# Two gated feed-forward phases around ELU linear attention with a memory

A Trainium2 kernel in raw Bass for eight cores, and a series of changes to it. Each change is traced through the code, then its result is given.

The kernel processes 4096 tokens in eight blocks of 512 through four phases: P normalizes the input, A and C run coupled feed-forward cycles, and B runs linear attention with an ELU feature map, a running state and a memory read. Each engine has its own program, and all of them are ordered only by semaphores. The tensor engine takes the eight PSUM banks in strict rotation: `take` waits for `bank_free` of the previous use, the last matmul of a group raises `bank_full`, and the scalar or vector engine that drains the bank raises `bank_free`. From phase A on, token tiles live in four slots of `xr`, and transposed blocks live in two halves of `xt`. The sync queue refills both after waiting on store, normalize and bank signals.

## The inputs

The reference program's inputs, by name, type and shape, before any split over the cores:

~~~text
L0_attn_hidden_states: float32 [8, 4096, 1024]
L0_attn_w_q: float32 [1024, 1024]
L0_attn_w_k: float32 [1024, 1024]
L0_attn_w_v: float32 [1024, 1024]
L0_attn_w_o: float32 [1024, 1024]
L0_attn_gate: float32 [1]
L0_attn_memory: float32 [1024, 1024]
L0_attn_memory_norm: float32 [1024]
L0_ffn_cn_w1: float32 [1024, 1024]
L0_ffn_cn_b1: float32 [1024]
L0_ffn_cn_w2: float32 [1024, 512]
L0_ffn_cn_b2: float32 [512]
L0_ffn_cn_w3: float32 [512, 256]
L0_ffn_cn_b3: float32 [256]
L0_ffn_cn_w4: float32 [256, 1]
L0_ffn_cn_b4: float32 [1]
L0_ffn_gc_w1: float32 [1024, 512]
L0_ffn_gc_b1: float32 [512]
L0_ffn_gc_w2: float32 [512, 256]
L0_ffn_gc_b2: float32 [256]
L0_ffn_gc_w3: float32 [256, 1]
L0_ffn_gc_b3: float32 [1]
L0_ffn_adaptive_range: float32 [1]
~~~

## The kernel

This version passes the check below. Parts that the changes do not touch are left out, as marked.

~~~python
import numpy as np
from contextlib import ExitStack
import concourse.bass as bass
import concourse.mybir as mybir
from concourse.bass_utils import run_bass_kernel_spmd
F32 = mybir.dt.float32
BF16 = mybir.dt.bfloat16
AF = mybir.ActivationFunctionType
ALU = mybir.AluOpType
AX = mybir.AxisListType
D = 1024
SEQ = 4096
DT = 8
T = 512
NB = SEQ // T
NTT = 4
LN_EPS = 1e-5
EPS = 1e-6
P_B1, P_B2, P_B3, P_GB1, P_GB2, P_MN, P_W4, P_GW3 = 0, 8, 12, 14, 18, 20, 28, 30
P_GATE, P_B4, P_GB3, P_AR, P_N = 32, 33, 34, 35, 36
K_TILES = (0, 1, 6, 7)
U_TILES = (2, 3, 4, 5)
V_TILES = (0, 1, 6, 7)
NG = 24
FILL = [(2, 2, 5), (2, 2, 5), (3, 3, 0)]
FILL_FIRST = [(0, 0, 0), (2, 2, 5), (2, 3, 0)]
FOLD_ONLY = [(1, 1, 3), (1, 1, 3), (3, 3, 0)]
FOLD_MORE = [(3, 2, 0), (3, 2, 0), (3, 3, 0)]
VALUES = [(1, 1, 1), (1, 1, 1), (1, 1, 0)]
AHEAD = {"A": [2, 3, 4, None, 5, 6, 7, None], "C": [1, 2, 3, 4, 5, 6, 7, None]}
SLOT = {"A": [0, 1, 2, 0, 1, 0, 1, 0], "C": [0, 1, 0, 1, 0, 1, 0, 1]}
FOLD_V, FOLD_M = 3, 5
P_UV = {**{4 + i: (0, i) for i in range(8)}, **{12 + i: (1, i) for i in range(5)},
        18: (1, 5), 19: (1, 6), 20: (1, 7), 24: (2, 0), 25: (2, 1)}
P_L2, P_L3, P_L4 = 17, 19, 20
P_SUMS = {4 * b + 7: b for b in range(2, NB - 1)}
P_LAST = 10
QK_ORDER = ["qk"] + ["kq"] * (NB - 1)
def qk_index(which, b, et):
    return 16 * b + 8 * QK_ORDER[b].index(which) + et
def qk_key(n):
    return "QK", QK_ORDER[n // 16][n % 16 // 8], n // 16, n % 8
def part(table, k, place, first=0):
    first += sum(sum(f) for f in table[:k]) + sum(table[k][:place])
    return range(first, first + table[k][place])
# ... lines 46 to 60 left out
    def __init__(self, sem, counts, final):
        self.sem = sem
        self.counts = counts
        self.final = final
        self.n = 0
    def up(self, key, by=1):
        self.n += by
        self.counts[key] = self.n
        return self.sem, by
    def at(self, key):
        if self.final:
            return self.sem, self.counts[key]
        return self.sem, self.counts.get(key, 1)
    def now(self):
        return self.sem, self.n
class Banks:
    def __init__(self, slots, final):
        self.slots = slots
        self.final = final
        self.n = 0
    def take(self, key):
        self.slots[key] = (self.n % 8, self.n // 8)
        self.n += 1
        return self.slots[key]
    def at(self, key):
        if self.final:
            return self.slots[key]
        return self.slots.get(key, (0, 0))
def build_program():
    plan = {}
    emit(plan, False)
    return emit(plan, True)
def emit(plan, final):
# ... lines 94 to 96 left out
    def din(name, shape):
        return nc.dram_tensor(name, shape, F32, kind="ExternalInput").ap()
# ... lines 99 to 110 left out
    out = nc.dram_tensor("out", [SEQ, D], F32, kind="ExternalOutput").ap()
    xn1_d = nc.dram_tensor("xn1_d", [NB, T, D], BF16, kind="Internal").ap()
    xn2_d = nc.dram_tensor("xn2_d", [NB, T, D], BF16, kind="Internal").ap()
    xn3_d = nc.dram_tensor("xn3_d", [NB, T, D], BF16, kind="Internal").ap()
    sk_d = nc.dram_tensor("sk_d", [NB - 1, D, T], BF16, kind="Internal").ap()
    x1_d = nc.dram_tensor("x1_d", [SEQ, D], F32, kind="Internal").ap()
    x2_d = nc.dram_tensor("x2_d", [SEQ, D], F32, kind="Internal").ap()
    top = [1152]
    def sb(name, shape, dt, off=None):
        n = int(np.prod(shape[1:])) * (4 if dt == F32 else 2)
        if off is None:
            off = top[0]
            top[0] += -(-n // 32) * 32
        return nc.alloc_sbuf_tensor_at(name, shape, dt, offset=off), off
# ... lines 125 to 144 left out
    s_bf, sbf = sb("s_bf", [128, DT, D], BF16)
    u_a, _ = sb("u_a", [128, 2, DT, T], BF16, sf)
    v_a, _ = sb("v_a", [128, 2, DT, T], BF16, sf + 16384)
    u_c, _ = sb("u_c", [128, 2, DT, T], BF16, sf)
    v_c, _ = sb("v_c", [128, 2, DT, T], BF16, sf + 16384)
    p1_a, _ = sb("p1_a", [128, DT, T], BF16, sbf)
    h1_a, _ = sb("h1_a", [128, DT, T], BF16, sbf + 8192)
# ... lines 152 to 154 left out
    xr, xro = sb("xr", [128, 4, D], F32)
    xtok, _ = sb("xtok", [128, NTT, D], BF16)
    xtok_b, _ = sb("xtok_b", [128, NTT, D], BF16, xro)
    r0 = top[0]
    top[0] += 40960
    ffn = {}
    for ph in "AC":
        ffn[ph] = dict(
            w1n=sb("w1n_" + ph, [128, 4, D], BF16, r0 if ph == "A" else xa)[0],
            h2=sb("h2_" + ph, [128, 4, T], BF16, r0 + 16384)[0],
            h3=sb("h3_" + ph, [128, 2, T], BF16, r0 + 20480)[0],
            ctr=sb("ctr_" + ph, [128, 12, 32], F32, r0 + 22528)[0],
            kt=sb("kt_" + ph, [128, 2, T], F32, r0 + 32768 if ph == "A" else xa + 8192)[0],
            xs=sb("xs_" + ph, [128, 4, T], BF16, r0 + 36864 if ph == "A" else xa + 12288)[0],
            cbf=sb("cbf_" + ph, [128, T], BF16, r0 + 30720)[0],
            th=sb("th_" + ph, [128, 3, T], F32, r0 + 24576)[0])
    tq_a, _ = sb("tq_a", [128, 2, D], F32, r0 + 8192)
    tq_7, _ = sb("tq_7", [128, NTT, D], F32, sf)
    xb0, _ = sb("xb0", [128, NTT, D], F32, sf + 16384)
    tq_c, _ = sb("tq_c", [128, NTT, D], F32, xa + 32768)
    ffn["A"].update(u=[u_a[:, 0], u_a[:, 1], u_x], v=[v_a[:, 0], v_a[:, 1], v_x], p1=p1_a, h1=h1_a)
    ffn["C"].update(u=[u_c[:, 0], u_c[:, 1]], v=[v_c[:, 0], v_c[:, 1]], p1=p1_c, h1=h1_c)
    v_sb, _ = sb("v_sb", [128, NTT, D], BF16, r0)
    skt, _ = sb("skt", [128, NTT, D], BF16, r0 + 8192)
    sk, _ = sb("sk", [128, DT, T], BF16, r0 + 16384)
    sq, _ = sb("sq", [128, DT, T], BF16, r0 + 24576)
    a_t, _ = sb("a_t", [128, 1280], BF16, r0 + 32768)
    ebuf, _ = sb("ebuf", [128, 2, T], BF16, r0 + 36864)
    zmn, _ = sb("zmn", [128, DT, 2], BF16, r0 + 38912)
    A_OFF = [0, 512, 896, 1152]
    idb, _ = sb("idb", [128, 128], BF16)
    mask, _ = sb("mask", [128, T], BF16)
    onesz, _ = sb("onesz", [128, 128], BF16)
    pack, _ = sb("pack", [128, P_N], F32)
    ones32, _ = sb("ones32", [128, 128], F32, r0 + 24576)
    iota_a, _ = sb("iota_a", [128, 128], F32, r0 + 28672)
    iota_b, _ = sb("iota_b", [128, 128], F32, r0 + 29696)
# ... lines 192 to 213 left out
    msum, _ = sb("msum", [128, DT], F32, r0 + 31744)
    m_bf, _ = sb("m_bf", [128, DT], BF16, r0 + 31776)
    h1g, _ = sb("h1g", [128, 4], BF16, r0 + 31808)
    h2g, _ = sb("h2g", [128, 2], BF16, r0 + 31840)
    zacc, _ = sb("zacc", [128, DT], F32, r0 + 35904)
    zf, _ = sb("zf", [128, DT], F32, r0 + 35936)
    assert top[0] <= 229344, top[0]
    ps = nc.alloc_psum_tensor("ps", [128, 8, 512], F32)
    def sem(name):
        return st.enter_context(nc.semaphore(name))
    def sig(name):
        return Signal(sem(name), plan.setdefault(name, {}), final)
    bank_full = [sem(f"bank_full{i}") for i in range(8)]
    bank_free = [sem(f"bank_free{i}") for i in range(8)]
    banks = Banks(plan.setdefault("banks", {}), final)
    const_ld = sig("const_ld")
    x0_ld = [sig(f"x0_ld{i}") for i in range(8)]
    xr_ld = [sig(f"xr_ld{i}") for i in range(4)]
    xb0_ld = [sig(f"xb0_ld{i}") for i in range(4)]
    xr_st = [sig(f"xr_st{i}") for i in range(4)]
    xt_ld = [sig(f"xt_ld{i}") for i in range(2)]
    xn1_st = [sig(f"xn1_st{i}") for i in range(8)]
    xn2_st = [sig(f"xn2_st{i}") for i in range(4)]
    xn3_st = [sig(f"xn3_st{i}") for i in range(4)]
    sk_st = sig("sk_st")
    skt_ld = sig("skt_ld")
    w1_ld = sig("w1_ld")
    w2_ld = sig("w2_ld")
    gw_ld = sig("gw_ld")
    wv_ld = sig("wv_ld")
    mem_ld = sig("mem_ld")
    wqk_ld = [sig(f"wqk_ld{i}") for i in range(2)]
    pool_seq = sig("pool_seq")
    dve_seq = sig("dve_seq")
    gate_ok = sig("gate_ok")
    iota_ok = sig("iota_ok")
    misc_ok = sig("misc_ok")
# ... lines 251 to 253 left out
    nrm_ok = sig("nrm_ok")
    xn_ok = sig("xn_ok")
    w1n_ok = sig("w1n_ok")
    mul_ok = sig("mul_ok")
    pre_ok = sig("pre_ok")
    turn_ok = sig("turn_ok")
# ... lines 260 to 273 left out
    def spread_buffer(ph, b, tt):
        if ph == "C":
            return tq_c[:, tt, :]
        return tq_7[:, tt, :] if b == NB - 1 else tq_a[:, tt % 2, :]
    def uv_buffers(ph, b):
        return ffn[ph]["u"][SLOT[ph][b]], ffn[ph]["v"][SLOT[ph][b]]
    def xtok_tile(ph, b, tt):
        return (xtok_b if ph == "P" and b % 2 == 1 else xtok)[:, tt, :]
    def xt_item(ph, b):
        return "ABC".index(ph) * NB + b
    def xr_item(ph, tile):
        return "ABC".index(ph) * 32 + tile
    def pair(x, p):
        return x[:, 2 * p:2 * p + 2, :]
    def full_at(key):
        bk, use = banks.at(key)
        return bank_full[bk], use + 1
    def freed_at(key):
        bk, use = banks.at(key)
        return bank_free[bk], use + 1
    def tensor_program(te):
        def take(key):
            bk, use = banks.take(key)
            if use:
                te.wait_ge(bank_free[bk], use)
            return bk
        def transposes(ph, b):
            for bk2 in range(4):
                bk = take(("T", ph, b, bk2))
                dst = ps[:, bk, :].bitcast(BF16)
                for half_ in range(2):
                    dt = 2 * bk2 + half_
                    for tt in range(NTT):
                        if bk2 == 0 and half_ == 0:
                            te.wait_ge(*xn_ok.at((ph, b, tt)))
                        i = te.transpose(out=dst[:, half_ * T + tt * 128:half_ * T + tt * 128 + 128],
                                         in_=xtok_tile(ph, b, tt)[:, dt * 128:(dt + 1) * 128],
                                         identity=idb[:, :])
                i.then_inc(bank_full[bk], 1)
        def xt_ready(ph, b):
            if ph == "A" and b < 2:
                te.wait_ge(*freed_at(("T", "P", b, 1)))
                te.wait_ge(*freed_at(("T", "P", b, 3)))
            else:
                te.wait_ge(*xt_ld[b % 2].at((ph, b)))
# ... lines 319 to 389 left out
        def fold_group(which, g):
            src = wv_st if which == "v" else mem_st
            if g == 0:
                te.wait_ge(*(wv_ld if which == "v" else mem_ld).at("ld"))
            dt, eh = g // 2, g % 2
            bk = take(("F", which, g))
# ... lines 396 to 399 left out
            i.then_inc(bank_full[bk], 1)
        def value_group(b, g):
            tt, eh = g // 2, g % 2
            if g == 0:
                te.wait_ge(*xt_ld[b % 2].at(("B", b)))
                if b == 0:
                    te.wait_ge(*freed_at(("F", "v", 14)))
                    te.wait_ge(*freed_at(("F", "v", 15)))
            bk = take(("VO", b, g))
            for dt in range(DT):
                i = te.matmul(out=ps[:, bk, :], lhsT=xt[:, b % 2, dt, tt * 128:(tt + 1) * 128],
                              rhs=wvo[:, dt, eh * T:(eh + 1) * T],
                              start=(dt == 0), stop=(dt == DT - 1))
            i.then_inc(bank_full[bk], 1)
        def qk_group(b, which, et):
            if b == 0 and et == 0:
                te.wait_ge(*wqk_ld["qk".index(which)].at("ld"))
            w_sb = wq_sb if which == "q" else wk_sb
            bk = take(("QK", which, b, et))
            for dt in range(DT):
                i = te.matmul(out=ps[:, bk, :], lhsT=w_sb[:, dt, et * 128:(et + 1) * 128],
                              rhs=xt[:, b % 2, dt, :], start=(dt == 0), stop=(dt == DT - 1))
            i.then_inc(bank_full[bk], 1)
        def token_sums(ph, b):
            bk = take(("M", ph, b))
            for dt in range(DT):
                for tt in range(NTT):
                    if dt == 0:
                        te.wait_ge(*xn_ok.at((ph, b, tt)))
                    i = te.matmul(out=ps[:, bk, dt:dt + 1],
                                  lhsT=xtok_tile(ph, b, tt)[:, dt * 128:(dt + 1) * 128],
                                  rhs=onesz[:, 0:1], start=(tt == 0), stop=(tt == NTT - 1),
                                  skip_group_check=True)
            i.then_inc(bank_full[bk], 1)
        def scores(b):
            te.wait_ge(*freed_at(("QK", "q", b, DT - 1)))
            te.wait_ge(*freed_at(("QK", "k", b, DT - 1)))
            for jt in range(NTT):
                bk = take(("A", b, jt))
                n = T - jt * 128
                for dt in range(DT):
                    i = te.matmul(out=ps[:, bk, 0:n], lhsT=sk[:, dt, jt * 128:(jt + 1) * 128],
                                  rhs=sq[:, dt, jt * 128:T], start=(dt == 0), stop=(dt == DT - 1))
                i.then_inc(bank_full[bk], 1)
        def denominators(b):
            bk = take(("D", b))
            te.wait_ge(*zmn_ok.at(b))
            for tt in range(NTT):
                o = ps[:, bk, 2 * tt:2 * tt + 2]
                for dt in range(DT):
                    te.matmul(out=o, lhsT=sq[:, dt, tt * 128:(tt + 1) * 128], rhs=zmn[:, dt, :],
                              start=(dt == 0), stop=False, skip_group_check=True)
                te.wait_ge(*freed_at(("A", b, tt)))
                for jt in range(tt + 1):
                    a = A_OFF[jt] + (tt - jt) * 128
                    i = te.matmul(out=o, lhsT=a_t[:, a:a + 128], rhs=onesz[:, 0:2], start=False,
                                  stop=(jt == tt), skip_group_check=True)
            i.then_inc(bank_full[bk], 1)
        def memory_out(b, tt, eh):
            if b == 0 and tt == 0 and eh == 0:
                te.wait_ge(*freed_at(("F", "m", 14)))
                te.wait_ge(*freed_at(("F", "m", 15)))
            if tt == 0 and eh == 0:
                te.wait_ge(*freed_at(("QK", "q", b, DT - 1)))
            bk = take(("PM", b, tt, eh))
            for dt in range(DT):
                i = te.matmul(out=ps[:, bk, :], lhsT=sq[:, dt, tt * 128:(tt + 1) * 128],
                              rhs=wmo[:, dt, eh * T:(eh + 1) * T],
                              start=(dt == 0), stop=(dt == DT - 1))
            i.then_inc(bank_full[bk], 1)
        def local_out(b, tt, eh):
            bk = take(("PL", b, tt, eh))
            if tt == 0 and eh == 0:
                te.wait_ge(*freed_at(("VO", b, 7)))
                if b > 0:
                    te.wait_ge(*sbf_ok.at((b - 1, 15)))
# ... lines 476 to 484 left out
            i.then_inc(bank_full[bk], 1)
        def state_group(b, g):
            dt, eh = g // 2, g % 2
            if g == 0:
                te.wait_ge(*skt_ld.at(b))
            bk = take(("S", b, g))
            for jt in range(NTT):
                i = te.matmul(out=ps[:, bk, :], lhsT=skt[:, jt, dt * 128:(dt + 1) * 128],
                              rhs=v_sb[:, jt, eh * T:(eh + 1) * T],
                              start=(jt == 0), stop=(jt == NTT - 1))
            i.then_inc(bank_full[bk], 1)
# ... lines 496 to 529 left out
            if i in P_SUMS:
                token_sums("P", P_SUMS[i])
        token_sums("P", NB - 1)
        uv_group("A", 2, 6)
        uv_group("A", 2, 7)
        gnet("A", 1)
        uv_group("A", 2, 8)
        gnet("A", 2)
        uv_group("A", 2, 9)
        gnet("A", 3)
        for b in range(NB):
            for k in range(3):
                if b > 0 or k > 0:
                    cycle("A", b, k)
        for b in range(NB):
            for which in QK_ORDER[b]:
                for et in range(DT):
                    qk_group(b, which, et)
                if 0 < b < NB - 1 and which == "k" or b == NB - 1 and which == "q":
                    for g in range(8):
                        value_group(b, g)
                if b > 0 and which == "k":
                    token_sums("B", b - 1)
            if 0 < b < NB - 1:
                for g in range(16):
                    state_group(b, g)
            if b == 0:
                memory_out(b, 0, 0)
                memory_out(b, 0, 1)
            scores(b)
            if b > 0:
                memory_out(b, 0, 0)
                memory_out(b, 0, 1)
            denominators(b)
            for tt in range(NTT):
                for eh in range(2):
                    if tt > 0:
                        memory_out(b, tt, eh)
                    local_out(b, tt, eh)
            if b == 0:
                for g in range(16):
                    state_group(b, g)
        for g in range(NG):
            uv_group("C", 0, g)
            if g == 11:
                token_sums("B", NB - 1)
            if g in (13, 16, 19):
                gnet("C", (13, 16, 19).index(g) + 1)
        for b in range(NB):
            for k in range(3):
                cycle("C", b, k)
    def scalar_program(s):
        def normalize(ph, b, tt):
            i = 4 * b + tt
            if ph == "A" and b > 0:
                s.wait_ge(*xn2_st[tt].at(b - 1))
            elif ph == "A":
                s.wait_ge(*xn1_st[tt].at(4 * (NB - 2) + tt))
                s.wait_ge(*full_at(("M", "P", NB - 2)))
            elif ph == "B":
                s.wait_ge(*(xn3_st[tt].at(b - 1) if b > 0 else xn2_st[tt].at(NB - 1)))
                if b > 0 and tt == 0:
                    s.wait_ge(*full_at(("M", "B", b - 1)))
            elif b >= 2:
                s.wait_ge(*full_at(("M", "P", b - 2)))
                if b >= 4:
                    s.wait_ge(*xn1_st[i % 8].at(i - 8))
            if ph == "P":
                s.wait_ge(*x0_ld[i % 8].at(i))
                s.wait_ge(*stat_ok.at(i // 2))
                src, scale, bias = x0_ring[:, i % 8, :], st_r[:, i:i + 1], st_nmr[:, i:i + 1]
            elif ph == "A":
                s.wait_ge(*norm_ok.at(b))
                s.wait_ge(*x_ok.at((ph, i)))
                src, scale, bias = (xr[:, tt, :], tk[:, b % 2, 5, tt:tt + 1],
                                    tk[:, b % 2, 6, tt:tt + 1])
            else:
                s.wait_ge(*nrm_ok.at((b, tt)))
                src, scale, bias = xr[:, tt, :], st_r[:, i:i + 1], st_nmr[:, i:i + 1]
            s.activation(out=xtok_tile(ph, b, tt), in_=src, func=AF.Identity, scale=scale,
                         bias=bias).then_inc(*xn_ok.up((ph, b, tt)))
        def transposed(b):
            for bk2 in range(2):
                bk, use = banks.at(("T", "P", b, bk2))
                s.wait_ge(bank_full[bk], use + 1)
                s.activation(out=pair(xt[:, b], bk2),
                             in_=ps[:, bk, :].bitcast(BF16).rearrange("p (a t) -> p a t", a=2),
                             func=AF.Copy).then_inc(bank_free[bk], 1)
        def k_group(ph, b, g):
            et = g // 3
# ... lines 620 to 627 left out
            s.activation(out=ffn[ph]["kt"][:, et % 2, :], in_=ps[:, bk, :],
                         func=AF.Copy).then_inc(bank_free[bk], 1)
        def spread(ph, b, tt):
            x, t, sc = xr[:, tt, :], spread_buffer(ph, b, tt), tk[:, b % 2]
            s.wait_ge(*tok_ok.at((ph, b)))
            s.wait_ge(*xr_ld[tt].at(xr_item(ph, 4 * b + tt)))
            if ph == "A" and b < NB - 1:
                if 4 * b + tt >= 2:
# ... lines 636 to 654 left out
        def gelu2(ph, b, k):
            for et in range(4):
                bk, use = banks.at(("L2", ph, b, k, et))
                s.wait_ge(bank_full[bk], use + 1)
                s.activation(out=ffn[ph]["h2"][:, et, :], in_=ps[:, bk, :], func=AF.Gelu,
                             bias=pack[:, P_B2 + et:P_B2 + et + 1]).then_inc(bank_free[bk], 1)
        def gelu3(ph, b, k):
            for et in range(2):
                bk, use = banks.at(("L3", ph, b, k, et))
                s.wait_ge(bank_full[bk], use + 1)
                s.activation(out=ffn[ph]["h3"][:, et, :], in_=ps[:, bk, :], func=AF.Gelu,
                             bias=pack[:, P_B3 + et:P_B3 + et + 1]).then_inc(bank_free[bk], 1)
        def tanh4(ph, b, k):
            if b > 0 and k == 0:
# ... lines 669 to 671 left out
            s.activation(out=ffn[ph]["th"][:, k, :], in_=ps[:, bk, :], func=AF.Tanh, scale=0.5,
                         bias=b4h).then_inc(bank_free[bk], 1)
        def gnet(ph, layer):
            bk, use = banks.at(("G", ph, layer))
# ... lines 676 to 684 left out
            else:
                i = s.activation(out=gtan[ph], in_=ps[:, bk, 0:1], func=AF.Tanh, scale=0.5,
                                 bias=gb3h)
            i.then_inc(bank_free[bk], 1)
        def fold_group(which, g):
            if g % 2 == 1:
# ... lines 691 to 694 left out
            s.activation(out=dst[:, g // 2, 0:T], in_=ps[:, bk, :],
                         func=AF.Copy).then_inc(bank_free[bk], 1)
        def value_group(b, g):
            bk, use = banks.at(("VO", b, g))
            s.wait_ge(bank_full[bk], use + 1)
            s.activation(out=v_sb[:, g // 2, (g % 2) * T:(g % 2 + 1) * T], in_=ps[:, bk, :],
                         func=AF.Copy).then_inc(bank_free[bk], 1)
        def filler(ph, b, k, place):
            for kind, which, g in fillers(ph, b, k, place):
# ... lines 704 to 738 left out
        def elu(b, which, et):
# ... lines 740 to 744 left out
            s.activation(out=ebuf[:, n % 2, :], in_=ps[:, bk, :],
                         func=AF.Exp).then_inc(*e_ok.up(n))
        def state_group(b, g):
            dt, eh = g // 2, g % 2
            s.wait_ge(*freed_at(("S", b, g)))
            if b > 0 and g == 0:
                s.wait_ge(*full_at(("PL", b, NTT - 1, 1)))
            s.activation(out=s_bf[:, dt, eh * T:(eh + 1) * T], in_=s_f[:, dt, eh * T:(eh + 1) * T],
                         func=AF.Copy).then_inc(*sbf_ok.up((b, g)))
# ... lines 754 to 781 left out
        k_group("A", 2, 9)
        gnet("A", 3)
        for b in range(NB):
            for k in range(3):
                if b > 0 or k > 0:
                    cycle("A", b, k)
        normalize("A", NB - 2, 3)
        nc.scalar.preload_act_table_set("exp_and_others")
        for b in range(NB):
            for which in QK_ORDER[b]:
                for et in range(DT):
                    elu(b, which, et)
                    if b == 0 and which == "k":
                        if et % 2 == 1:
                            spread("A", NB - 1, et // 2)
                    elif b > 0 and which == "k":
                        if et == 1:
                            normalize("B", b - 1, 3)
                    elif 0 < b < NB - 1:
                        state_group(b - 1, 8 + et)
                    elif b > 0:
                        state_group(b - 1, et)
                if 0 < b < NB - 1 and which == "k":
                    for g in range(8):
                        value_group(b, g)
                        state_group(b - 1, g)
                if b == NB - 1 and which == "q":
                    for g in range(8):
                        value_group(b, g)
                        state_group(b - 1, 8 + g)
            if b == 0:
                for tt in range(NTT):
                    normalize("A", NB - 1, tt)
            for tt in range(3):
                normalize("B", b, tt)
        k_group("C", 0, 0)
        k_group("C", 0, 3)
        normalize("B", NB - 1, 3)
        nc.scalar.preload_act_table_set("gelu_and_others")
        for g in range(6, NG):
            k_group("C", 0, g)
            if g in (13, 16, 19):
                gnet("C", (13, 16, 19).index(g) + 1)
        for p in range(4):
            gelu1("C", 0, 0, p)
        for b in range(NB):
            for k in range(3):
                cycle("C", b, k)
        for tt in range(NTT):
            spread("C", NB - 1, tt)
    def vector_program(v):
        def step(i):
            i.then_inc(*dve_seq.up(dve_seq.n))
            v.wait_ge(*dve_seq.now())
        def statistics(ph, b, tt):
            if tt == 0 and b >= 2:
                v.wait_ge(*stat2_ok.at((ph, b - 2)))
            elif tt == 0 and ph == "B":
                v.wait_ge(*stat2_ok.at(("P", NB - 2 + b)))
            if ph == "P":
# ... lines 842 to 851 left out
        def transposed(b):
            for bk2 in range(2, 4):
                bk, use = banks.at(("T", "P", b, bk2))
                v.wait_ge(bank_full[bk], use + 1)
                v.tensor_copy(out=pair(xt[:, b], bk2),
                              in_=ps[:, bk, :].bitcast(BF16).rearrange("p (a t) -> p a t", a=2)
                              ).then_inc(bank_free[bk], 1)
        def uv_group(ph, b, g):
            et, which = g // 3, g % 3
# ... lines 861 to 866 left out
            if which == 1:
                v.scalar_tensor_tensor(out=u[:, et, :], in0=ps[:, bk, :],
                                       scalar=pack[:, P_B1 + et:P_B1 + et + 1],
                                       in1=ffn[ph]["kt"][:, et % 2, :], op0=ALU.add,
                                       op1=ALU.add).then_inc(bank_free[bk], 1)
            else:
                v.tensor_tensor(out=vv[:, et, :], in0=ffn[ph]["kt"][:, et % 2, :],
                                in1=ps[:, bk, :], op=ALU.subtract).then_inc(bank_free[bk], 1)
        def feature_sums(ph, b):
            if ph == "A" and b < 2:
# ... lines 877 to 906 left out
        def token_sums(ph, b):
            bk, use = banks.at(("M", ph, b))
            v.wait_ge(bank_full[bk], use + 1)
            v.tensor_copy(out=macc[:, :, b], in_=ps[:, bk, 0:DT]).then_inc(bank_free[bk], 1)
        def mean_of_tokens(ph):
            v.wait_ge(*freed_at(("M", "P" if ph == "A" else "B", NB - 1)))
            step(v.tensor_reduce(out=msum[:, :], in_=macc[:, :, :], axis=AX.X, op=ALU.add))
            v.tensor_scalar(out=m_bf[:, :], in0=msum[:, :], scalar1=1.0 / SEQ, scalar2=None,
                            op0=ALU.mult).then_inc(*msum_ok.up(ph))
        def coupling_offset(ph):
            v.wait_ge(*freed_at(("G", ph, 3)))
            v.tensor_scalar(out=c0[ph], in0=gtan[ph], scalar1=ar7, scalar2=0.1, op0=ALU.mult,
                            op1=ALU.add).then_inc(*c0_ok.up(ph))
            v.wait_ge(*c0_ok.at(ph))
# ... lines 921 to 930 left out
        def coupled(ph, b, k):
# ... lines 932 to 940 left out
            for p in range(5):
                if p < 4:
                    i = v.tensor_tensor(out=pair(term, p), in0=pair(vv, p), in1=c, op=ALU.mult)
                    i.then_inc(*mul_ok.up((ph, b, k, p)))
                if p > 0:
                    v.wait_ge(*mul_ok.at((ph, b, k, p - 1)))
                    i = v.tensor_tensor(out=pair(p1, p - 1), in0=pair(p1, p - 1),
                                        in1=pair(u, p - 1), op=ALU.add)
# ... lines 949 to 971 left out
        def fold_group(which, g):
# ... lines 973 to 976 left out
            dst = wvo if which == "v" else wmo
            v.tensor_copy(out=dst[:, g // 2, T:D], in_=ps[:, bk, :]).then_inc(bank_free[bk], 1)
        def filler(ph, b, k, place):
            for n, (kind, which, g) in enumerate(fillers(ph, b, k, place)):
# ... lines 981 to 1002 left out
        def elu(b, which, et):
# ... lines 1004 to 1008 left out
            if which == "q":
                v.scalar_tensor_tensor(out=sq[:, et, :], in0=ps[:, bk, :], scalar=1.0,
                                       in1=ebuf[:, n % 2, :], op0=ALU.add,
                                       op1=ALU.max).then_inc(bank_free[bk], 1)
            else:
                if et == 0:
                    v.wait_ge(*(sk_st.at(b - 1) if b else norm_ok.at(NB - 1)))
                v.scalar_tensor_tensor(out=sk[:, et, :], in0=ps[:, bk, :], scalar=1.0,
                                       in1=ebuf[:, n % 2, :], op0=ALU.add, op1=ALU.max,
                                       accum_out=zacc[:, et:et + 1]).then_inc(bank_free[bk], 1)
        def state(b):
            for g in range(16):
# ... lines 1021 to 1026 left out
                else:
                    v.wait_ge(*sbf_ok.at((b - 1, g)))
                    i = v.tensor_tensor(out=s, in0=s, in1=ps[:, bk, :], op=ALU.add)
                i.then_inc(bank_free[bk], 1)
        def attention(b):
            if b == 0:
# ... lines 1033 to 1044 left out
            for jt in range(NTT):
# ... lines 1046 to 1048 left out
                v.tensor_tensor(out=a_t[:, A_OFF[jt]:A_OFF[jt] + n], in0=ps[:, bk, 0:n],
                                in1=mask[:, 0:n], op=ALU.mult).then_inc(bank_free[bk], 1)
            if b == 0:
                combine("A", NB - 1, 3)
# ... lines 1053 to 1056 left out
            v.tensor_scalar(out=rlm[:, 0, :, :],
                            in0=ps[:, bk, 0:2 * NTT].rearrange("p (t c) -> p c t", c=2),
                            scalar1=EPS, scalar2=None, op0=ALU.max).then_inc(bank_free[bk], 1)
            v.wait_ge(bank_free[bk], use + 1)
            step(v.reciprocal(out=rlm[:, 1, :, :], in_=rlm[:, 0, :, :]))
            v.tensor_scalar(out=rlm[:, 0, 0, :], in0=rlm[:, 1, 0, :], scalar1=omg,
                            scalar2=None, op0=ALU.mult)
            step(v.tensor_scalar(out=rlm[:, 0, 1, :], in0=rlm[:, 1, 1, :], scalar1=gact,
                                 scalar2=None, op0=ALU.mult))
            if b == NB - 1:
                feature_sums("C", 0)
            if b < NB - 1:
                if b == 0:
                    step(v.tensor_copy(out=zf[:, :], in_=zacc[:, :]))
                else:
                    step(v.tensor_tensor(out=zf[:, :], in0=zf[:, :], in1=zacc[:, :], op=ALU.add))
                v.tensor_copy(out=zmn[:, :, 0], in_=zf[:, :]).then_inc(*zmn_ok.up(b + 1))
            for tt in range(NTT):
                if b == 0:
                    v.wait_ge(*xb0_ld[tt].at("ld"))
                    v.wait_ge(*xr_st[tt].at(xr_item("A", 4 * (NB - 1) + tt)))
                    v.wait_ge(*xn_ok.at(("A", NB - 1, tt)))
                else:
                    v.wait_ge(*xr_ld[tt].at(xr_item("B", 4 * b + tt)))
                for eh in range(2):
                    x = xr[:, tt, eh * T:(eh + 1) * T]
                    x0 = xb0[:, tt, eh * T:(eh + 1) * T] if b == 0 else x
                    bk, use = banks.at(("PM", b, tt, eh))
                    v.wait_ge(bank_full[bk], use + 1)
                    v.scalar_tensor_tensor(out=x, in0=ps[:, bk, :], scalar=rlm[:, 0, 1, tt:tt + 1],
                                           in1=x0, op0=ALU.mult, op1=ALU.add).then_inc(bank_free[bk], 1)
                    v.wait_ge(bank_free[bk], use + 1)
                    bk, use = banks.at(("PL", b, tt, eh))
                    v.wait_ge(bank_full[bk], use + 1)
                    v.scalar_tensor_tensor(out=x, in0=ps[:, bk, :], scalar=rlm[:, 0, 0, tt:tt + 1],
                                           in1=x, op0=ALU.mult, op1=ALU.add).then_inc(bank_free[bk], 1)
                statistics("B", b, tt)
            if b == 0:
                v.wait_ge(*x_ok.at(("A", 4 * NB - 1)))
                state(b)
        v.wait_ge(*const_ld.at("pack"))
        v.wait_ge(*iota_ok.at("iota"))
        v.tensor_tensor(out=idb[:, :], in0=iota_a[:, :], in1=iota_b[:, :], op=ALU.is_equal)
        v.tensor_tensor(out=mask[:, 0:128], in0=iota_a[:, :], in1=iota_b[:, :], op=ALU.is_ge)
        v.memset(mask[:, 128:T], 1.0)
        v.memset(ones32[:, :], 1.0)
        step(v.memset(onesz[:, :], 0.0))
        v.memset(onesz[:, 0:128:32], 1.0)
        v.tensor_copy(out=w4r[:, :, :],
# ... lines 1106 to 1119 left out
        v.tensor_scalar(out=actv, in0=ps[:, bk, 0:1], scalar1=EPS, scalar2=None,
                        op0=ALU.is_ge).then_inc(bank_free[bk], 1)
        v.wait_ge(bank_free[bk], use + 1)
        v.tensor_tensor(out=gact, in0=gsig, in1=actv, op=ALU.mult).then_inc(*misc_ok.up("misc"))
        v.wait_ge(*misc_ok.at("misc"))
# ... lines 1125 to 1172 left out
    def gpsimd_program(g):
        def step(i):
            i.then_inc(*pool_seq.up(pool_seq.n))
            g.wait_ge(*pool_seq.now())
        def tt_(o, a, b, op):
            step(g.tensor_tensor(out=o, in0=a, in1=b, op=op))
        def ts_(o, a, s1, s2, op0, op1=None):
            if op1 is None:
                step(g.tensor_scalar(out=o, in0=a, scalar1=s1, scalar2=None, op0=op0))
            else:
                step(g.tensor_scalar(out=o, in0=a, scalar1=s1, scalar2=s2, op0=op0, op1=op1))
# ... lines 1184 to 1224 left out
        def couplings(ph, b):
# ... lines 1226 to 1230 left out
            if b > 1:
                g.wait_ge(*x_ok.at((ph, 4 * (b - 2) + 3)))
                if ph == "A":
                    g.wait_ge(*xn_ok.at((ph, b - 2, 3)))
            ts_(ck[:, :, :], ffn[ph]["ctr"][:, :, 0].rearrange("p (k t) -> p k t", k=3),
                kap, c0[ph], ALU.mult, ALU.add)
# ... lines 1237 to 1270 left out
        def store_tile(ph, b, tt):
# ... lines 1272 to 1274 left out
            g.dma_start(out=dst[i * 128:(i + 1) * 128, :],
                        in_=xr[:, tt, :]).then_inc(*xr_st[tt].up(xr_item(ph, i), 16))
        def store_normalized(ph, b, tt):
            dst, signal = (xn2_d, xn2_st[tt]) if ph == "A" else (xn3_d, xn3_st[tt])
            g.wait_ge(*xn_ok.at((ph, b, tt)))
            g.dma_start(out=dst[b, tt * 128:(tt + 1) * 128, :],
                        in_=xtok[:, tt, :]).then_inc(*signal.up(b, 16))
        def load(dst, src, n, step, signal, key):
            for t in range(0, n, step):
                g.dma_start(out=dst[:, t:t + step, :],
                            in_=src[:, t:t + step, :]).then_inc(*signal.up(key, 16))
# ... lines 1286 to 1294 left out
        for j in range(2 * NB):
# ... lines 1296 to 1301 left out
            if j == 6:
                load(gw1a, gw1, DT, 4, gw_ld, "A")
                load(gw2a, gw2, 4, 4, gw_ld, "A")
        g.wait_ge(*xn_ok.at(("P", NB - 1, NTT - 1)))
        load(wo_st, woT, DT, 4, wv_ld, "ld")
        g.wait_ge(*freed_at(("G", "A", 2)))
# ... lines 1308 to 1350 left out
        for tt in range(NTT):
            g.wait_ge(*xr_st[tt].at(xr_item("C", 4 * (NB - 1) + tt)))
    def sync_program(q):
        def load_tiles(ph, b):
            src = {"A": hs, "B": x1_d, "C": x2_d}[ph]
            for tt in range(NTT):
                i = 4 * b + tt
                n = xr_item(ph, i)
                if n < 4:
                    q.wait_ge(*full_at(("M", "P", NB - 1)))
                    for k in range(4, 8):
                        q.wait_ge(*xn1_st[k].at(4 * (NB - 2) + k))
                if n >= 4:
                    q.wait_ge(*xr_st[tt].at(n - 4))
                    before = "ABC"[(n - 4) // 32], ((n - 4) % 32) // 4
                    if before[0] != "C":
                        q.wait_ge(*xn_ok.at((before[0], before[1], tt)))
                q.dma_start(out=xr[:, tt, :],
                            in_=src[i * 128:(i + 1) * 128, :]).then_inc(*xr_ld[tt].up(n, 16))
        def load_first():
            q.wait_ge(*mul_ok.at(("A", NB - 1, 2, 3)))
            for tt in range(NTT):
                q.wait_ge(*xr_st[tt].at(xr_item("A", tt)))
                q.dma_start(out=xb0[:, tt, :],
                            in_=x1_d[tt * 128:(tt + 1) * 128, :]).then_inc(*xb0_ld[tt].up("ld", 16))
        def load_xt(ph, b):
            src = {"A": xn1_d, "B": xn2_d, "C": xn3_d}[ph]
            n = xt_item(ph, b) - 2
            if n < NB:
                q.wait_ge(*freed_at(("UV", "A", n, NG - 1)))
            elif n < 2 * NB:
                q.wait_ge(*freed_at(("QK", QK_ORDER[n - NB][1], n - NB, DT - 1)))
                if n == 2 * NB - 1:
                    q.wait_ge(*freed_at(("VO", NB - 1, 7)))
            else:
                q.wait_ge(*freed_at(("UV", "C", n - 2 * NB, NG - 1)))
            for tt in range(NTT):
                if ph == "A":
                    q.wait_ge(*xn1_st[(4 * b + tt) % 8].at(4 * b + tt))
                else:
                    q.wait_ge(*(xn2_st if ph == "B" else xn3_st)[tt].at(b))
            q.dma_start(out=xt[:, b % 2], in_=src[b],
                        transpose=True).then_inc(*xt_ld[b % 2].up((ph, b), 16))
        def transpose_sk(b):
            q.wait_ge(*freed_at(("QK", "k", b, DT - 1)))
            q.dma_start(out=sk_d[b].rearrange("(a p) t -> p a t", p=128),
                        in_=sk[:, :, :]).then_inc(*sk_st.up(b, 16))
            q.wait_ge(*sk_st.at(b))
            if b > 0:
                q.wait_ge(*full_at(("S", b - 1, 15)))
            else:
                q.wait_ge(*x_ok.at(("A", 4 * NB - 5)))
            q.dma_start(out=skt[:, :, :], in_=sk_d[b],
                        transpose=True).then_inc(*skt_ld.up(b, 16))
        q.dma_start(out=pack[:, :], in_=packed).then_inc(*const_ld.up("pack", 16))
        def store_normalized(i):
            q.wait_ge(*xn_ok.at(("P", i // 4, i % 4)))
            q.dma_start(out=xn1_d[i // 4, i % 4 * 128:(i % 4 + 1) * 128, :],
                        in_=xtok_tile("P", i // 4, i % 4)).then_inc(*xn1_st[i % 8].up(i, 16))
        for i in range(SEQ // 128):
# ... lines 1411 to 1414 left out
            if i == 28:
                load_xt("A", 3)
            if i >= 8:
                q.wait_ge(*xn_ok.at(("P", (i - 8) // 4, i % 4)))
            q.dma_start(out=x0_ring[:, i % 8, :],
                        in_=hs[i * 128:(i + 1) * 128, :]).then_inc(*x0_ld[i % 8].up(i, 16))
            if i >= 16:
                store_normalized(i - 8)
        for i in range(24, 32):
            store_normalized(i)
        load_tiles("A", 0)
        following = {1: ("A", 4), 2: ("A", 5), 3: ("A", 6), 5: ("A", 7), 6: ("B", 0), 7: ("B", 1)}
        for b in range(1, NB):
            if b in following:
                load_xt(*following[b])
            load_tiles("A", b)
        for b in range(NB):
            if b == 0:
                load_first()
                transpose_sk(b)
            else:
                load_tiles("B", b)
            if 0 < b < NB - 1:
                transpose_sk(b)
            if b + 2 < NB:
                load_xt("B", b + 2)
            else:
                load_xt("C", b + 2 - NB)
        load_tiles("C", 0)
        load_xt("C", 2)
        for b in range(1, NB):
            if b + 2 < NB:
                load_xt("C", b + 2)
            load_tiles("C", b)
    with nc.Block() as blk:
        blk.tensor(tensor_program)
        blk.scalar(scalar_program)
        blk.vector(vector_program)
        blk.gpsimd(gpsimd_program)
        blk.sync(sync_program)
# ... lines 1455 to 1458 left out
    def a(name):
        return np.asarray(kwargs["L0_" + name], dtype=np.float32)
    def columns(name):
        return a(name).reshape(-1, 128).T
    def same(name):
        return np.broadcast_to(a(name).reshape(1, 1), (128, 1))
# ... lines 1465 to 1470 left out
    def rows(w):
        return np.ascontiguousarray(w.reshape(-1, 128, w.shape[1]).transpose(1, 0, 2))
# ... lines 1473 to 1491 left out
def kernel(**kwargs):
    in_maps = _prep_inputs(kwargs)
    nc = build_program()
    res = run_bass_kernel_spmd(nc, in_maps, core_ids=list(range(8)))
    return np.stack([res.results[i]["out"] for i in range(8)], axis=0)
~~~

## The check

Each version is built for the chip and then run in the instruction-level simulator with its race detector on. The run must end, and the outputs must be finite and agree with the reference within bounds. A version can fail by a data race (a PSUM bank conflict among them), a semaphore race, a deadlock, NaN or inf, wrong values, a read of memory that it has not written, or a refusal by the build. The simulator fills memory that was never written with NaN and refuses most reads of bytes that still belong to an earlier tile.

## Change 1, to the kernel above

~~~diff
--- before.py
+++ after.py
@@ -170,7 +170,6 @@
             th=sb("th_" + ph, [128, 3, T], F32, r0 + 24576)[0])
     tq_a, _ = sb("tq_a", [128, 2, D], F32, r0 + 8192)
     tq_7, _ = sb("tq_7", [128, NTT, D], F32, sf)
-    xb0, _ = sb("xb0", [128, NTT, D], F32, sf + 16384)
     tq_c, _ = sb("tq_c", [128, NTT, D], F32, xa + 32768)
     ffn["A"].update(u=[u_a[:, 0], u_a[:, 1], u_x], v=[v_a[:, 0], v_a[:, 1], v_x], p1=p1_a, h1=h1_a)
     ffn["C"].update(u=[u_c[:, 0], u_c[:, 1]], v=[v_c[:, 0], v_c[:, 1]], p1=p1_c, h1=h1_c)
@@ -229,7 +228,6 @@
     const_ld = sig("const_ld")
     x0_ld = [sig(f"x0_ld{i}") for i in range(8)]
     xr_ld = [sig(f"xr_ld{i}") for i in range(4)]
-    xb0_ld = [sig(f"xb0_ld{i}") for i in range(4)]
     xr_st = [sig(f"xr_st{i}") for i in range(4)]
     xt_ld = [sig(f"xt_ld{i}") for i in range(2)]
     xn1_st = [sig(f"xn1_st{i}") for i in range(8)]
@@ -545,10 +543,9 @@
             for which in QK_ORDER[b]:
                 for et in range(DT):
                     qk_group(b, which, et)
-                if 0 < b < NB - 1 and which == "k" or b == NB - 1 and which == "q":
+                if b > 0 and which == "k":
                     for g in range(8):
                         value_group(b, g)
-                if b > 0 and which == "k":
                     token_sums("B", b - 1)
             if 0 < b < NB - 1:
                 for g in range(16):
@@ -797,18 +794,12 @@
                     elif b > 0 and which == "k":
                         if et == 1:
                             normalize("B", b - 1, 3)
-                    elif 0 < b < NB - 1:
+                    elif b > 0:
                         state_group(b - 1, 8 + et)
-                    elif b > 0:
-                        state_group(b - 1, et)
-                if 0 < b < NB - 1 and which == "k":
+                if b > 0 and which == "k":
                     for g in range(8):
                         value_group(b, g)
                         state_group(b - 1, g)
-                if b == NB - 1 and which == "q":
-                    for g in range(8):
-                        value_group(b, g)
-                        state_group(b - 1, 8 + g)
             if b == 0:
                 for tt in range(NTT):
                     normalize("A", NB - 1, tt)
@@ -1072,19 +1063,13 @@
                     step(v.tensor_tensor(out=zf[:, :], in0=zf[:, :], in1=zacc[:, :], op=ALU.add))
                 v.tensor_copy(out=zmn[:, :, 0], in_=zf[:, :]).then_inc(*zmn_ok.up(b + 1))
             for tt in range(NTT):
-                if b == 0:
-                    v.wait_ge(*xb0_ld[tt].at("ld"))
-                    v.wait_ge(*xr_st[tt].at(xr_item("A", 4 * (NB - 1) + tt)))
-                    v.wait_ge(*xn_ok.at(("A", NB - 1, tt)))
-                else:
-                    v.wait_ge(*xr_ld[tt].at(xr_item("B", 4 * b + tt)))
+                v.wait_ge(*xr_ld[tt].at(xr_item("B", 4 * b + tt)))
                 for eh in range(2):
                     x = xr[:, tt, eh * T:(eh + 1) * T]
-                    x0 = xb0[:, tt, eh * T:(eh + 1) * T] if b == 0 else x
                     bk, use = banks.at(("PM", b, tt, eh))
                     v.wait_ge(bank_full[bk], use + 1)
                     v.scalar_tensor_tensor(out=x, in0=ps[:, bk, :], scalar=rlm[:, 0, 1, tt:tt + 1],
-                                           in1=x0, op0=ALU.mult, op1=ALU.add).then_inc(bank_free[bk], 1)
+                                           in1=x, op0=ALU.mult, op1=ALU.add).then_inc(bank_free[bk], 1)
                     v.wait_ge(bank_free[bk], use + 1)
                     bk, use = banks.at(("PL", b, tt, eh))
                     v.wait_ge(bank_full[bk], use + 1)
@@ -1367,12 +1352,6 @@
                         q.wait_ge(*xn_ok.at((before[0], before[1], tt)))
                 q.dma_start(out=xr[:, tt, :],
                             in_=src[i * 128:(i + 1) * 128, :]).then_inc(*xr_ld[tt].up(n, 16))
-        def load_first():
-            q.wait_ge(*mul_ok.at(("A", NB - 1, 2, 3)))
-            for tt in range(NTT):
-                q.wait_ge(*xr_st[tt].at(xr_item("A", tt)))
-                q.dma_start(out=xb0[:, tt, :],
-                            in_=x1_d[tt * 128:(tt + 1) * 128, :]).then_inc(*xb0_ld[tt].up("ld", 16))
         def load_xt(ph, b):
             src = {"A": xn1_d, "B": xn2_d, "C": xn3_d}[ph]
             n = xt_item(ph, b) - 2
@@ -1380,8 +1359,6 @@
                 q.wait_ge(*freed_at(("UV", "A", n, NG - 1)))
             elif n < 2 * NB:
                 q.wait_ge(*freed_at(("QK", QK_ORDER[n - NB][1], n - NB, DT - 1)))
-                if n == 2 * NB - 1:
-                    q.wait_ge(*freed_at(("VO", NB - 1, 7)))
             else:
                 q.wait_ge(*freed_at(("UV", "C", n - 2 * NB, NG - 1)))
             for tt in range(NTT):
@@ -1430,10 +1407,8 @@
             load_tiles("A", b)
         for b in range(NB):
             if b == 0:
-                load_first()
                 transpose_sk(b)
-            else:
-                load_tiles("B", b)
+            load_tiles("B", b)
             if 0 < b < NB - 1:
                 transpose_sk(b)
             if b + 2 < NB:
~~~

The change removes `xb0` and `load_first`, so block 0 of phase B reads its residual from `xr` through `load_tiles`, and it puts the last block's value groups after "k" without the VO wait in `load_xt`. Two things are to be checked: whether `xr` is refilled only after its phase A readers finish, and whether the last block's value matmuls finish reading `xt` before `load_xt` overwrites it.

For block 0, `load_tiles("B", 0)` has n = 32 + tt, so it waits on `xr_st[tt]` for item 28 + tt and on `xn_ok` for ("A", 7, tt). The first is the eighth store of that slot, count 128, which includes the store of tile tt that `load_first` awaited. The second is ACT's `normalize("A", 7, tt)`, itself behind `x_ok`. The `tt` loop of `attention` touches `x` only after `xr_ld[tt]` reaches its ninth load, count 144. `combine("A", NB - 1, 3)` stands before that wait, so the chain can finish, and the refill follows the phase A readers.

`load_xt("C", 1)` has n = 15 and waits for the bank of ("QK", "q", 7, 7). The PE now issues k groups, eight value groups, `token_sums("B", 6)`, then q groups. The Trainium skill's page "TensorE: Matmul & The Clock Gate" says MATMULs complete in program order, so the 64 value matmuls end before that bank fills. ACT reads the k, VO and q banks in the same order, as in blocks 1 to 6, so the banks turn over. `xt[:, 1]` is overwritten only after its last reader.

Verdict: it passes the check.

Result: the version passed the check.

## Change 2, on top of change 1

~~~diff
--- before.py
+++ after.py
@@ -550,13 +550,9 @@
             if 0 < b < NB - 1:
                 for g in range(16):
                     state_group(b, g)
-            if b == 0:
-                memory_out(b, 0, 0)
-                memory_out(b, 0, 1)
             scores(b)
-            if b > 0:
-                memory_out(b, 0, 0)
-                memory_out(b, 0, 1)
+            memory_out(b, 0, 0)
+            memory_out(b, 0, 1)
             denominators(b)
             for tt in range(NTT):
                 for eh in range(2):
@@ -794,12 +790,18 @@
                     elif b > 0 and which == "k":
                         if et == 1:
                             normalize("B", b - 1, 3)
+                    elif 0 < b < NB - 1:
+                        state_group(b - 1, 8 + et)
                     elif b > 0:
-                        state_group(b - 1, 8 + et)
-                if b > 0 and which == "k":
+                        state_group(b - 1, et)
+                if 0 < b < NB - 1 and which == "k":
                     for g in range(8):
                         value_group(b, g)
                         state_group(b - 1, g)
+                if b == NB - 1 and which == "q":
+                    for g in range(8):
+                        value_group(b, g)
+                        state_group(b - 1, 8 + g)
             if b == 0:
                 for tt in range(NTT):
                     normalize("A", NB - 1, tt)
~~~

The change issues block 0's first two `memory_out` calls after `scores` in `tensor_program`, and in `scalar_program` it places the last block's `value_group` copies after the "q" passes. Two things are to be checked: whether block 0's A, PM and D banks are filled in an order `attention` can drain, and whether the last block's VO and QK banks are filled in an order `scalar_program` can drain.

In block 0 the PE takes A0 to A3, PM(0,0), PM(0,1), D and PL(0,0): eight takes, eight distinct banks. `attention` drains the four A banks, then D, then PM and PL in turn. The ninth take, PL(0,1), needs A0's bank. The thirteenth, PL(1,1), needs the bank of PM(0,0), which was filled at the fifth take and is freed once the vector engine has drained A0 to A3 and D, all issued by then. Block 0 drains.

In block 7 `tensor_program` issues eight k groups, VO(7,0) to VO(7,7), `token_sums("B", 6)`, then the q groups. The eight value groups hold all eight banks, so `token_sums` is the ninth take and waits for the bank of VO(7,0). Only ACT's `value_group(7, 0)` frees it.

That call now stands behind all eight `elu` calls for "q". The first of them reads the bank of the first q group, which the PE issues only after `token_sums`. The PE waits for ACT's value copy, ACT waits for the PE's q group, and the vector engine waits in its own `token_sums`. None can advance.

Verdict: it deadlocks.

Result: the version deadlocked.

~~~text
DeadlockException: Deadlock detected!
simulate(): machine quiescent with 5 timeline(s) still parked — deadlock:
  Core 0: PE waits for ACT, ACT waits for PE.
  Core 0: PE is stuck at I-7413 (EventSemaphore, just before kernel.py:427): bank_free5 (Sem113) is 106 and must be >= 107. ACT I-12328 (Activation, kernel.py:693) would add 1, but comes 41 instructions after I-12287, where ACT is stuck; 50 more instructions would add to it.
  Core 0: ACT is stuck at I-12287 (EventSemaphore, just before kernel.py:738): bank_full6 (Sem106) is 107 and must be >= 108. PE I-7458 (Matmult, kernel.py:418) would add 1, but comes 45 instructions after I-7413, where PE is stuck; 49 more instructions would add to it.
[cut]
~~~

## Change 3, on top of change 1

~~~diff
--- before.py
+++ after.py
@@ -550,13 +550,9 @@
             if 0 < b < NB - 1:
                 for g in range(16):
                     state_group(b, g)
-            if b == 0:
-                memory_out(b, 0, 0)
-                memory_out(b, 0, 1)
             scores(b)
-            if b > 0:
-                memory_out(b, 0, 0)
-                memory_out(b, 0, 1)
+            memory_out(b, 0, 0)
+            memory_out(b, 0, 1)
             denominators(b)
             for tt in range(NTT):
                 for eh in range(2):
~~~

The change makes `tensor_program` issue the first two `memory_out` calls after `scores` in block 0, as it does in the other blocks. Two things are to be checked: whether the new rotation of the A, PM and D banks lets `tensor_program` and `attention` both advance, and whether `memory_out` in block 0 still reads `sq` and `wmo` only after they are written.

`QK_ORDER[0]` is "qk", so the eight takes before `scores(0)` are the k groups. A0 to A3 reuse the banks of k0 to k3, PM(0,0) and PM(0,1) those of k4 and k5, D that of k6, and PL(0,0) that of k7. The vector engine frees all of these in `elu`, and `scores` already waits for k7. `attention` drains A0 to A3, D, PM(0,0), PL(0,0), PM(0,1), PL(0,1), then pairs in the PE's own order. Takes 9 to 12 need A0 to A3; takes 13 to 16 need PM(0,0), PM(0,1), D and PL(0,0). Each of those is freed using only takes already issued. The `xr_ld` wait between them depends on phase A tiles and the k groups, not on a later bank. Both programs advance.

The waits for `sq` and `wmo` stand inside `memory_out` and move with it. Groups 14 and 15 of ("F", "m") are the last halves that ACT and the vector engine copy into `wmo`, each in queue order. The wait on ("QK", "q", 0, 7) follows the last write of `sq`. Both operands are complete when read.

Verdict: it passes the check.

Result: the version passed the check.
